# A change to a kernel

A Trainium2 kernel in Tile for eight cores. Each change is traced through the code before it is run; then its result is given, and at the end why.

## The inputs

From the reference program:

~~~python
kernel_name = 'mk_hybrid_d1_jaxref_r8_1bcb6a'
~~~

The reference program's inputs, by name, type and shape, before any split over the cores:

~~~text
L0_attn_a_hidden_states: bfloat16 [4, 512, 256]
L0_attn_a_Wq: bfloat16 [256, 256]
L0_attn_a_bq: bfloat16 [256]
L0_attn_a_Wk: bfloat16 [256, 256]
L0_attn_a_bk: bfloat16 [256]
L0_attn_a_Wv: bfloat16 [256, 256]
L0_attn_a_bv: bfloat16 [256]
L0_attn_a_Wo: bfloat16 [256, 256]
L0_attn_a_bo: bfloat16 [256]
L0_attn_a_latent_keys: bfloat16 [64, 256]
L0_attn_b_Wq: bfloat16 [256, 256]
L0_attn_b_Wk: bfloat16 [256, 256]
L0_attn_b_Wv: bfloat16 [256, 256]
L0_attn_b_Wo: bfloat16 [256, 256]
L0_attn_b_Wg1: bfloat16 [8, 256]
L0_attn_b_Wg2: bfloat16 [256, 8]
L0_attn_b_o_norm_weight: bfloat16 [8]
L0_ffn_Wsh_up: bfloat16 [2, 256, 128]
L0_ffn_Wsh_down: bfloat16 [2, 128, 256]
L0_ffn_Wrt_up: bfloat16 [16, 256, 128]
L0_ffn_Wrt_down: bfloat16 [16, 128, 256]
L0_ffn_W_router: bfloat16 [256, 16]
~~~

## The kernel

This version passes the check below.

~~~python
import math
import numpy as np
import ml_dtypes
import concourse.bass as bass
from concourse import mybir
from concourse.replica_groups import get_cc_xor_peer_info
F32 = mybir.dt.float32
BF16 = mybir.dt.bfloat16
F16 = mybir.dt.float16
ALU = mybir.AluOpType
ACTF = mybir.ActivationFunctionType
AX = mybir.AxisListType
BIG = 1e30
MASK16 = 60000.0
SAFE = 28.0
N_EXP = 16
PTW = 768
OFF_A, OFF_B = 64, 576
Q_LO = (0, 64, 128, 192)
def input_shard_spec():
    return {"L0_attn_a_hidden_states": (("core_a", "core_b"), None, None)}
def _parity_tables():
    inv = 1.0 / 10000.0 ** (np.arange(0, 8, 2, dtype=np.float32) / np.float32(8))
    fut = np.zeros((2, 128, 2, 128), np.float32)
    rot = np.zeros((2, 128, 6, 16), np.float32)
    r = np.arange(128)
    def cs(chunk):
        pos = (chunk * 32 + r % 32).astype(np.float32)
        f = pos[:, None] * inv[None, :].astype(np.float32)
        c, s = np.cos(f), np.sin(f)
        return np.concatenate([c, c, -s, s], 1)
    for p in range(2):
        for t in range(2):
            chunk = 2 * (4 * t + r // 32) + p
            rot[p, :, t] = cs(chunk) * np.float32(1.0 / math.sqrt(8))
            for n in range(16):
                b, w = n // 4, n % 4
                kc = 2 * (2 * b + w % 2) + (p if w < 2 else 1 - p)
                fut[p, n, t] = np.where(kc == chunk, BIG, np.where(kc > chunk, -BIG, 0.0))
        for b in range(4):
            w = r // 32
            rot[p, :, 2 + b] = cs(2 * (2 * b + w % 2) + np.where(w < 2, p, 1 - p))
    return fut.reshape(2, 128, 256).astype(ml_dtypes.bfloat16), rot.reshape(2, 128, 96).astype(np.float16)
def _const_tables():
    r = np.arange(128)
    ident = np.eye(128, dtype=np.float32)
    tri = np.where(np.arange(64)[None, :] >= (r % 64)[:, None], 3.0e38, 0.0)
    ind = (r[:, None] // 32 == np.arange(4)[None, :]) / 32.0
    m8 = (r[:, None] // 16 == np.arange(8)[None, :]) * 1.0
    m16 = (r[:, None] // 8 == np.arange(16)[None, :]) * 1.0
    kc = np.zeros((128, 4, 24), np.float32)
    for b in range(4):
        kc[r, b, 4 * b + r // 32] = -MASK16
        kc[:, b, 16] = 256.0
    e0 = np.zeros((128, 128), np.float32)
    e0[0] = 1.0
    rsc = np.where((r % 32 >= 8) & (r % 32 < 24), MASK16, 1.0).astype(np.float32)[:, None]
    t16 = np.concatenate([ident, ind, kc.reshape(128, 96), e0], 1).astype(np.float16)
    pick = (r[:, None] == (np.arange(256) % 16)[None, :]) * 1.0
    tb = np.concatenate([ident, tri, m8, m16, pick], 1).astype(ml_dtypes.bfloat16)
    causal = np.zeros((128, 2, 512), np.float32)
    for t in range(2):
        for q in range(128):
            i = 4 * t + q // 32
            c0 = 128 * (i // 2) + 32 * (i % 2)
            causal[q, t, c0 + q % 32 + 1:c0 + 32] = -BIG
    return t16, tb, rsc, causal.astype(ml_dtypes.bfloat16)
def kernel(tc, ins, outs):
    from contextlib import ExitStack
    nc = tc.nc
    with ExitStack() as es:
        _body(tc, nc, ins, outs[0], es)
def _body(tc, nc, ins, out, es):
    V, S, G, T = nc.vector, nc.scalar, nc.gpsimd, nc.tensor
    W = {k.replace("L0_", ""): v for k, v in ins.items()}
    cpool = es.enter_context(tc.sbuf_pool(name="const", bufs=1))
    wpool = es.enter_context(tc.sbuf_pool(name="work", bufs=2))
    spool = es.enter_context(tc.sbuf_pool(name="small", bufs=4))
    mpool = es.enter_context(tc.sbuf_pool(name="mid", bufs=4))
    psum = es.enter_context(tc.psum_pool(name="psum", bufs=6))
    pacc = es.enter_context(tc.psum_pool(name="pacc", bufs=1))
    ET = mybir.EngineType
    def ct(shape, dt=BF16, name=None):
        return cpool.tile(shape, dt, name=name)
    def ps(shape, dt=F32, name="ps"):
        return psum.tile(shape, dt, tag="ps", name=name)
    prep_n = [0]
    def ps2(shape, dt=F32, name="psp"):
        prep_n[0] ^= 1
        return pacc.tile(shape, dt, tag=f"acc{prep_n[0]}", name=name)
    xown = ct([128, 2, 256], F16, name="xown")
    xpar = ct([128, 2, 256], F16, name="xpar")
    gath = [nc.dram_tensor(f"gathered{t}", [4, 256, 256], BF16) for t in range(2)]
    gview = [g.rearrange("b (i q s) d -> b q i s d", i=4, q=2, s=32) for g in gath]
    rank = nc.sync.snap(nc.sync.partition_id())
    par = nc.sync.snap(rank % 2)
    xin = ct([128, 2, 256], name="xin")
    xsrc = W["attn_a_hidden_states"][0].rearrange("(t i q s) d -> q t i s d", t=2, i=4, q=2, s=32)
    for t in range(2):
        nc.sync.dma_start(
            out=xin[:, t, :],
            in_=xsrc[bass.ds(par, 1), t].rearrange("q i s d -> (q i) s d"),
        )
    t16_np, tb_np, rsc_np, causal_np = _const_tables()
    fut_np, rot_np = _parity_tables()
    tb_d = nc.inline_tensor(tb_np, name="const_bf16")
    t16_d = nc.inline_tensor(t16_np, name="const_f16")
    rsc_d = nc.inline_tensor(rsc_np, name="const_f32")
    fut_d = nc.inline_tensor(fut_np, name="future_tables")
    rot_d = nc.inline_tensor(rot_np, name="rope_tables")
    tb = ct([128, tb_np.shape[1]], name="tb")
    t16 = ct([128, t16_np.shape[1]], F16, name="t16")
    rsc = ct([128, 1], F32, name="rsc")
    fut = ct([128, 2, 128], name="fut")
    rot = ct([128, 96], F16, name="rot")
    lat = ct([64, 256], name="lat")
    ident, tri, m8, m16, pick = tb[:, 0:128], tb[:, 128:192], tb[:, 192:200], tb[:, 200:216], tb[:, 216:472]
    ident16, ind = t16[:, 0:128], t16[:, 128:132]
    kconst = t16[:, 132:228].rearrange("p (b c) -> p b c", b=4)
    e0 = t16[:, 228:356]
    def load2(name, eng):
        t = ct([128, 2, 256], name="w_" + name)
        eng.dma_start(out=t[:], in_=W[name].rearrange("(t p) f -> p t f", p=128))
        return t
    nc.scalar.dma_start(out=tb[:], in_=tb_d[:])
    nc.scalar.dma_start(out=lat[:], in_=W["attn_a_latent_keys"][:, :])
    wq_a = load2("attn_a_Wq", nc.scalar)
    wo_a = load2("attn_a_Wo", nc.scalar)
    nc.sync.dma_start(out=t16[:], in_=t16_d[:])
    bqv = ct([128, 2, 2], name="bqv")
    nc.sync.dma_start(out=bqv[:, 0, :], in_=W["attn_a_bq"].rearrange("(t p) -> p t", p=128))
    wv_a = load2("attn_a_Wv", nc.sync)
    nc.sync.dma_start(out=bqv[:, 1, :], in_=W["attn_a_bv"].rearrange("(t p) -> p t", p=128))
    bo = ct([1, 256], name="bo")
    nc.sync.dma_start(out=bo[:], in_=W["attn_a_bo"].rearrange("(o f) -> o f", o=1))
    wr = ct([128, 2, 16], name="wr")
    nc.sync.dma_start(out=wr[:], in_=W["ffn_W_router"].rearrange("(p k) e -> p k e", k=2))
    wup = ct([128, 18, 2, 128], name="wup")
    wdn = ct([128, 18, 256], name="wdn")
    nc.sync.dma_start(out=wup[:, 0:2], in_=W["ffn_Wsh_up"].rearrange("e (p k) d -> p e k d", k=2))
    nc.sync.dma_start(out=wdn[:, 0:2], in_=W["ffn_Wsh_down"].rearrange("e p h -> p e h"))
    wq_b = load2("attn_b_Wq", nc.sync)
    wk_b = load2("attn_b_Wk", nc.sync)
    wv_b = load2("attn_b_Wv", nc.sync)
    wo_b = load2("attn_b_Wo", nc.sync)
    wg1 = ct([8, 256], name="wg1")
    nc.sync.dma_start(out=wg1[:], in_=W["attn_b_Wg1"][:, :])
    wg2 = ct([128, 2, 8], name="wg2")
    nc.sync.dma_start(out=wg2[:], in_=W["attn_b_Wg2"].rearrange("(t p) r -> p t r", p=128))
    for q in range(2):
        sl = slice(8 * q, 8 * q + 8)
        nc.sync.dma_start(out=wup[:, 2 + 8 * q:10 + 8 * q], in_=W["ffn_Wrt_up"][sl].rearrange("e (p k) d -> p e k d", k=2))
        nc.sync.dma_start(out=wdn[:, 2 + 8 * q:10 + 8 * q], in_=W["ffn_Wrt_down"][sl].rearrange("e p h -> p e h"))
    nc.sync.dma_start(out=rsc[:], in_=rsc_d[:])
    nc.sync.dma_start(out=fut[:], in_=fut_d[bass.ds(par, 1)].rearrange("q p (t c) -> (q p) t c", t=2))
    nc.sync.dma_start(out=rot[:], in_=rot_d[bass.ds(par, 1)].rearrange("q p f -> (q p) f"))
    causal_d = nc.inline_tensor(causal_np, name="causal_table")
    causal = ct([128, 2, 512], name="causal")
    nc.sync.dma_start(out=causal[:], in_=causal_d[:])
    onorm = ct([128, 8], name="onorm")
    nc.sync.dma_start(out=onorm[:], in_=W["attn_b_o_norm_weight"][:].partition_broadcast(128))
    cc = es.enter_context(tc.collective(replica_groups=[list(range(8))], shared_outs=[xpar[:], gath[0][:], gath[1][:]], sems=3))
    es.enter_context(tc.manual_schedule(engines={ET.PE, ET.Activation, ET.DVE, ET.Pool}))
    mhalf = ct([128, 16], F32, name="mhalf")
    V.memset(mhalf[:], -0.5)
    rows = ct([128, 256], F16, name="rows")
    V.memset(rows[:], 0.0)
    gpad = ct([128, 2, 128], F16, name="gpad")
    V.memset(gpad[:], 0.0)
    Vt = ct([128, 4, 32, 9], name="Vt")
    V.memset(Vt[:, :, :, 8:9], 1.0)
    dummy = ct([128, 1], F32, name="dummy")
    Qt = ct([128, 2, 32, 32], F16, name="Qt")
    Kt = ct([128, 4, 32, 32], F16, name="Kt")
    PT = ct([128, 32, PTW], name="PT")
    G.memset(Qt[:], 0.0)
    def key_consts(bs):
        for b in bs:
            G.tensor_copy(out=Kt[:, b, :, 8:32], in_=kconst[:, b].unsqueeze(1).to_broadcast([128, 32, 24]))
    def kslice(ap, k):
        return ap.rearrange("p (c k) -> p k c", k=2)[:, k]
    def tcols(t):
        return slice(t * 128, (t + 1) * 128)
    class LN:
        def __init__(self, src, t):
            self.src, self.t = src[:, t], t
        def bn(self):
            st = spool.tile([128, 6], F32, name="st")
            self.mv = spool.tile([128, 2], F32, name="mv")
            V.bn_stats(out=st[:], in_=self.src)
            self.st = st
        def fin(self):
            V.bn_aggr(out=self.mv[:], in_=self.st[:])
            self.rs = spool.tile([128, 1], F32, name="rs")
            V.tensor_scalar(out=self.rs[:], in0=self.mv[:, 1:2], scalar1=1e-5, scalar2=None, op0=ALU.add)
            G.tensor_tensor(out=self.rs[:], in0=self.rs[:], in1=mhalf[:, 0:1], op=ALU.pow)
        def stats(self):
            self.bn()
            self.fin()
        def norm(self):
            self.xn = wpool.tile([128, 256], F16, name="xn")
            V.tensor_scalar(
                out=self.xn[:], in0=self.src, scalar1=self.mv[:, 0:1], scalar2=self.rs[:], op0=ALU.subtract, op1=ALU.mult
            )
        def transpose(self):
            self.px = ps([128, 2, 128], F16)
            for k in range(2):
                T.transpose(self.px[:, k], kslice(self.xn[:], k), ident16)
        def put(self, dst):
            self.transpose()
            V.tensor_copy(out=dst, in_=self.px[:])
        def rest(self, dst):
            self.norm()
            self.put(dst)
    S.activation(dummy[:], mhalf[:, 0:1], ACTF.Exp)
    pt = ps([128, 2, 64], BF16)
    for j in range(2):
        T.transpose(pt[:, j], lat[:, j * 128:(j + 1) * 128], ident[0:64, 0:64])
    latT = ct([128, 2, 64], name="latT")
    V.tensor_copy(out=latT[:], in_=pt[:])
    latbd = ct([128, 2, 8, 64], name="latbd")
    for j in range(2):
        (V, G)[j].tensor_tensor(
            out=latbd[:, j],
            in0=latT[:, j].unsqueeze(1).to_broadcast([128, 8, 64]),
            in1=m8.unsqueeze(2).to_broadcast([128, 8, 64]),
            op=ALU.mult,
        )
    x1 = ct([128, 2, 256], F32, name="x1")
    xnT = ct([128, 2, 256], F16, name="xnT1")
    ln = [LN(xin, t) for t in range(2)]
    ln[0].stats()
    G.memset(PT[:, :, 0:64], 0.0)
    amat = ct([128, 2, 1024], F16, name="amat")
    for j in range(2):
        for k in range(2):
            pa = ps([128, 512])
            T.matmul(pa[:], lhsT=kslice(wq_a[:, j], k), rhs=latbd[:, j], start=True, stop=True)
            S.activation(amat[:, k, j * 512:(j + 1) * 512], pa[:], ACTF.Copy, scale=0.25)
    def transpose_w(w, strided, alloc=ps2):
        pw = alloc([128, 2, 256], BF16)
        for a in range(2):
            for o in range(2):
                src = kslice(w[:, o], a) if strided else w[:, o, a * 128:(a + 1) * 128]
                T.transpose(pw[:, a, o * 128:(o + 1) * 128], src, ident)
        return pw
    pwo = transpose_w(wo_a, False)
    woTa = ct([128, 2, 256], name="woTa")
    S.copy(out=woTa[:], in_=pwo[:])
    bqb = ct([128, 2, 128], name="bqb")
    V.tensor_scalar(
        out=bqb[:], in0=bqv[:, 0, :].unsqueeze(2).to_broadcast([128, 2, 128]), scalar1=0.25, scalar2=None, op0=ALU.mult
    )
    ln[0].rest(xnT[:, :, tcols(0)])
    ln[1].stats()
    G.memset(PT[:, :, 512:576], 0.0)
    ln[1].norm()
    w01 = [ct([128, 16, 64], F16, name=f"w01_{t}") for t in range(2)]
    exs = [ct([128, 16, 64], F16, name=f"ex_{t}") for t in range(2)]
    units = [(t, hh) for t in range(2) for hh in range(2)]
    pls, v8s, d4s, rcs = {}, {}, {}, {}
    def logits(t, hh):
        pl = pls[t, hh] = ps([128, 8, 64])
        for k in range(2):
            T.matmul(pl[:], lhsT=xnT[:, k, tcols(t)], rhs=amat[:, k, hh * 512:(hh + 1) * 512], start=(k == 0), stop=False)
        T.matmul(pl[:], lhsT=bqb[:, hh], rhs=latbd[:, hh], start=False, stop=True)
    def maxes(t, hh):
        pl = pls[t, hh]
        v8 = v8s[t, hh] = ct([128, 8, 8], F32, name=f"v8_{t}{hh}")
        for h in range(8):
            V.max(out=v8[:, h], in_=pl[:, h])
        nm = d4s[t, hh, 0] = ct([128, 8], F32, name=f"nm_{t}{hh}")
        V.tensor_scalar(out=nm[:], in0=v8[:, :, 0], scalar1=-1.0, scalar2=None, op0=ALU.mult)
        d4 = d4s[t, hh] = ct([128, 8, 4], F32, name=f"d4_{t}{hh}")
        V.tensor_tensor(out=d4[:], in0=v8[:, :, 0:4], in1=v8[:, :, 0:1].to_broadcast([128, 8, 4]), op=ALU.subtract)
    def exps(t, hh):
        d4, nm = d4s[t, hh], d4s[t, hh, 0]
        S.activation(d4[:], d4[:], ACTF.Exp)
        for h in range(8):
            S.activation(exs[t][:, hh * 8 + h], pls[t, hh][:, h], ACTF.Exp, bias=nm[:, h:h + 1])
    def mask(t, hh):
        hsl = slice(hh * 8, hh * 8 + 8)
        V.tensor_tensor(
            out=w01[t][:, hsl], in0=pls[t, hh][:], in1=v8s[t, hh][:, :, 3:4].to_broadcast([128, 8, 64]), op=ALU.is_ge
        )
        s4 = spool.tile([128, 8], F32, name="s4")
        rc = spool.tile([128, 8], F16, name="rc")
        V.tensor_reduce(out=s4[:], in_=d4s[t, hh][:], axis=AX.X, op=ALU.add)
        with nc.allow_low_precision("softmax weights are kept in fp16"):
            V.reciprocal(out=rc[:], in_=s4[:])
        G.tensor_tensor(
            out=w01[t][:, hsl], in0=w01[t][:, hsl], in1=rc[:].unsqueeze(2).to_broadcast([128, 8, 64]), op=ALU.mult
        )
    def weigh(t, hh):
        hsl = slice(hh * 8, hh * 8 + 8)
        V.tensor_tensor(out=exs[t][:, hsl], in0=exs[t][:, hsl], in1=w01[t][:, hsl], op=ALU.mult)
    wTs = [ct([128, 8, 128], F16, name=f"wT{t}") for t in range(2)]
    def wtrans(t, q):
        pq = ps([128, 4, 128], F16)
        for u in range(4):
            T.transpose(pq[:, u], exs[t][:, (4 * q + u) * 2:(4 * q + u) * 2 + 2, :], ident16)
        return pq
    def wcopy(t, q, pq):
        (S.copy if q == 0 else V.tensor_copy)(out=wTs[t][:, 4 * q:4 * q + 4], in_=pq[:])
    bmat = ct([128, 8, 256], F16, name="bmat")
    cmat = ct([128, 2, 256], F16, name="cmat")
    pos = {}
    def attn_out(t, q):
        if q == 0:
            pos[t] = ps([128, 256])
            for k in range(2):
                T.matmul(pos[t][:], lhsT=xnT[:, k, tcols(t)], rhs=cmat[:, k], start=(k == 0), stop=False)
            T.matmul(pos[t][:], lhsT=e0, rhs=rows[:], start=False, stop=False)
        for kt in range(4 * q, 4 * q + 4):
            T.matmul(pos[t][:], lhsT=wTs[t][:, kt], rhs=bmat[:, kt], start=False, stop=(kt == 7))
        if q:
            V.tensor_tensor(out=x1[:, t], in0=pos[t][:], in1=xin[:, t], op=ALU.add)
    def bpart(kk):
        pb = ps2([128, 2, 256])
        for u in range(2):
            kt = 2 * kk + u
            T.matmul(
                pb[:, u], lhsT=latbd[:, kt // 4, (kt % 4) * 2:(kt % 4) * 2 + 2, :], rhs=woTa[:, kt // 4],
                start=True, stop=True,
            )
        S.copy(out=bmat[:, 2 * kk:2 * kk + 2], in_=pb[:])
    wqg = ct([128, 2, 512], name="wqg")
    wkv = ct([128, 2, 512], name="wkv")
    woTb = ct([128, 2, 256], name="woTb")
    wg2T = ct([8, 256], name="wg2T")
    def prep(w, strided, dst, alloc=ps2):
        pw = transpose_w(w, strided, alloc)
        S.copy(out=dst, in_=pw[:])
    def gate_weights():
        pg = ps([8, 256], BF16)
        for o in range(2):
            T.transpose(pg[:, o * 128:(o + 1) * 128], wg2[:, o], ident)
        S.copy(out=wg2T[:], in_=pg[:])
        pg2 = ps([128, 2, 256])
        for k in range(2):
            T.matmul(pg2[:, k], lhsT=kslice(wg1[:], k), rhs=wg2T[:], start=True, stop=True)
        S.copy(out=wqg[:, :, 256:512], in_=pg2[:])
    def warm(n):
        if n:
            pw = ps([128, 512], name="warm")
            for _ in range(n):
                T.matmul(pw[:, 0:256], lhsT=ident, rhs=wup[:, 2], start=True, stop=True)
    logits(0, 0)
    ln[1].transpose()
    bpart(0)
    bpart(1)
    logits(0, 1)
    maxes(0, 0)
    exps(0, 0)
    V.tensor_copy(out=xnT[:, :, tcols(1)], in_=ln[1].px[:])
    bpart(2)
    bpart(3)
    logits(1, 0)
    maxes(0, 1)
    exps(0, 1)
    logits(1, 1)
    pcm = ps2([128, 2, 256])
    for k in range(2):
        for j in range(2):
            T.matmul(pcm[:, k], lhsT=kslice(wv_a[:, j], k), rhs=woTa[:, j], start=(j == 0), stop=(j == 1))
    S.copy(out=cmat[:], in_=pcm[:])
    pbr = ps2([1, 256])
    for j in range(2):
        T.matmul(pbr[:], lhsT=bqv[:, 1, j:j + 1], rhs=woTa[:, j], start=(j == 0), stop=(j == 1))
    mask(0, 0)
    maxes(1, 0)
    exps(1, 0)
    mask(0, 1)
    key_consts((0, 1))
    weigh(0, 0)
    pq = wtrans(0, 0)
    wcopy(0, 0, pq)
    maxes(1, 1)
    exps(1, 1)
    S.activation(dummy[:], exs[1][:, 15, 0:1], ACTF.Gelu)
    V.tensor_tensor(out=rows[0:1], in0=pbr[:], in1=bo[:], op=ALU.add)
    weigh(0, 1)
    pq = wtrans(0, 1)
    mask(1, 0)
    wcopy(0, 1, pq)
    attn_out(0, 0)
    mask(1, 1)
    key_consts((2, 3))
    weigh(1, 0)
    attn_out(0, 1)
    pq = wtrans(1, 0)
    wcopy(1, 0, pq)
    prep(wq_b, True, wqg[:, :, 0:256])
    ln = [LN(x1, t) for t in range(2)]
    weigh(1, 1)
    pq = wtrans(1, 1)
    wcopy(1, 1, pq)
    ln[0].stats()
    prep(wk_b, True, wkv[:, :, 0:256])
    attn_out(1, 0)
    attn_out(1, 1)
    flag = ct([1, 1], mybir.dt.int32, name="flag")
    bound = {}
    def gram():
        pgr = bound["p"] = ps([128, 4, 128])
        for i in range(4):
            w = (wqg, wkv)[i // 2][:, :, 128 * (i % 2):128 * (i % 2) + 128]
            for k in range(2):
                T.matmul(pgr[:, i], lhsT=w[:, k], rhs=w[:, k], start=(k == 0), stop=(k == 1))
    def magnitudes():
        mag = bound["a"] = wpool.tile([128, 4, 128], BF16, name="mag")
        S.activation(mag[:], bound["p"][:], ACTF.Abs)
    def row_sums():
        mag = bound["a"]
        prs = ps([128, 4, 16])
        for i in range(4):
            T.matmul(prs[:, i], lhsT=mag[:, i], rhs=m16, start=True, stop=True)
        bound["s"] = prs
    def decide():
        prs = bound["s"]
        mx = bound["m"] = spool.tile([128, 2], BF16, name="rowmax")
        V.tensor_reduce(out=mx[:], in_=prs[:].rearrange("p (w f) h -> p w (f h)", w=2), axis=AX.X, op=ALU.max)
        pt_ = ps([1, 2, 128], BF16, name="pbound")
        for i in range(2):
            T.transpose(pt_[:, i], bound["m"][:, i:i + 1], ident)
        top = spool.tile([1, 2], F32, name="top")
        V.tensor_reduce(out=top[:], in_=pt_[:], axis=AX.X, op=ALU.max)
        V.tensor_tensor(out=top[:, 0:1], in0=top[:, 0:1], in1=top[:, 1:2], op=ALU.mult)
        V.tensor_scalar(out=flag[:], in0=top[:, 0:1], scalar1=(SAFE * math.sqrt(8) / 256) ** 2, scalar2=None, op0=ALU.is_gt)
    def ffn(src, ln, emit, nw):
        xT = wpool.tile([128, 2, 256], F16, name="xT")
        gT = wpool.tile([128, 256], F16, name="gT")
        pr = ps([128, 2, 16], name="pr")
        r8 = spool.tile([128, 2, 8], F32, name="r8")
        th = spool.tile([128, 2, 16], F32, name="th")
        ln[1].bn()
        ln[0].norm()
        ln[1].fin()
        warm(nw[0])
        ln[0].put(xT[:, :, tcols(0)])
        warm(nw[3])
        for k in range(2):
            T.matmul(pr[:, 0], lhsT=xT[:, k, tcols(0)], rhs=wr[:, k], start=(k == 0), stop=(k == 1))
        warm(nw[1])
        ln[1].rest(xT[:, :, tcols(1)])
        warm(nw[2])
        for k in range(2):
            T.matmul(pr[:, 1], lhsT=xT[:, k, tcols(1)], rhs=wr[:, k], start=(k == 0), stop=(k == 1))
        mids = [None] * 9
        def up(i):
            pu = ps([128, 2, 256])
            for u in range(2):
                for k in range(2):
                    T.matmul(pu[:, u], lhsT=wup[:, 2 * i + u, k], rhs=xT[:, k], start=(k == 0), stop=(k == 1))
            mids[i] = cpool.tile([128, 2, 256], BF16, tag=f"mid_{i}", name=f"mid_{i}")
            S.activation(mids[i][:], pu[:], ACTF.Gelu)
        gates = {}
        def spread(i):
            gates[i] = mpool.tile([128, 2, 256], F16, name="gb")
            for u in range(2):
                V.stream_shuffle(out=gates[i][:, u].bitcast(F32), in_=gT[:].bitcast(F32), mask=[2 * i + u - 2] * 32)
        def weight(i, eng):
            eng.tensor_tensor(out=mids[i][:], in0=mids[i][:], in1=gates[i][:], op=ALU.mult)
        def down(i, t):
            for u in range(2):
                e = 2 * i + u
                T.matmul(acc[t][:], lhsT=mids[i][:, u, tcols(t)], rhs=wdn[:, e], start=(e == 0), stop=(e == 17))
        for t in range(2):
            V.max(out=r8[:, t], in_=pr[:, t])
        V.tensor_tensor(out=th[:], in0=pr[:], in1=r8[:, :, 0:1].to_broadcast([128, 2, 16]), op=ALU.subtract)
        S.activation(th[:], th[:], ACTF.Tanh, scale=0.5)
        top2 = spool.tile([128, 2, 16], F32, name="top2")
        re = spool.tile([128, 2, 16], F32, name="re")
        rsum = spool.tile([128, 2], F32, name="rsum")
        V.tensor_tensor(out=top2[:], in0=pr[:], in1=r8[:, :, 1:2].to_broadcast([128, 2, 16]), op=ALU.is_ge)
        V.tensor_scalar(out=re[:], in0=th[:], scalar1=-1.0, scalar2=1.0, op0=ALU.mult, op1=ALU.add)
        V.reciprocal(out=re[:], in_=re[:])
        V.scalar_tensor_tensor(out=re[:], in0=th[:], scalar=1.0, in1=re[:], op0=ALU.add, op1=ALU.mult)
        V.tensor_reduce(out=rsum[:], in_=re[:], axis=AX.X, op=ALU.add)
        V.tensor_tensor(out=top2[:], in0=top2[:], in1=re[:], op=ALU.mult)
        V.reciprocal(out=rsum[:], in_=rsum[:])
        V.tensor_tensor(
            out=gpad[:].rearrange("p t (q c) -> p t q c", q=4)[:, :, :, 0:16],
            in0=top2[:].unsqueeze(2).to_broadcast([128, 2, 4, 16]),
            in1=rsum[:].unsqueeze(2).unsqueeze(3).to_broadcast([128, 2, 4, 16]), op=ALU.mult,
        )
        acc = [pacc.tile([128, 256], F32, tag=f"acc{t}", name=f"acc{t}") for t in range(2)]
        for i in range(5):
            up(i)
        pg = ps([128, 256], F16)
        for t in range(2):
            T.transpose(pg[:, tcols(t)], gpad[:, t], ident16)
        V.tensor_copy(out=gT[:], in_=pg[:])
        for i in range(5, 9):
            up(i)
        for i in (1, 3, 5, 7):
            spread(i)
            spread(i + 1)
            weight(i, V)
            weight(i + 1, G if i < 5 else V)
        order = [(i, t) for i in range(4) for t in range(2)]
        order += [(4, 0), (5, 0), (6, 0), (4, 1), (7, 0), (8, 0)]
        order += [(i, 1) for i in range(5, 9)]
        for i, t in order:
            down(i, t)
            if (i, t) == (8, 0):
                emit(0, acc[0])
        emit(1, acc[1])
    x2 = ct([128, 2, 256], F32, name="x2")
    ln3 = []
    def emit1(t, a):
        V.tensor_tensor(out=x2[:, t], in0=a[:], in1=x1[:, t], op=ALU.add)
        ln3.append(LN(x2, t))
        ln3[t].bn()
        if t:
            ln3[0].norm()
        ln3[t].fin()
    ffn(x1, ln, emit1, nw=(2, 4, 3, 2))
    gram()
    gate_weights()
    magnitudes()
    prep(wv_b, True, wkv[:, :, 256:512], ps)
    for t in range(2):
        ln3[t].transpose()
        px = ln3[t].px
        if not t:
            ln3[1].norm()
        V.tensor_copy(out=xown[:, :, tcols(t)], in_=px[:])
    inc0 = 16
    for arm in tc.SwitchCoreId([mybir.EngineType.Pool], n=256):
        peer = get_cc_xor_peer_info(arm.logical, 1, node_id_4=arm.node_id_4)
        inc0 = bin(peer.peer_dma_mask).count("1")
        cc.remote_dma(
            xpar[:].rearrange("p k t -> p (k t)"), xown[:].rearrange("p k t -> p (k t)"),
            remote_sem=cc.sems[0], pid=peer.peer_pid, routing_id=peer.peer_routing_id, dma_engine_mask=peer.peer_dma_mask,
        )
    cc.wait_inc(cc.sems[0], inc0, acquire=[xpar[:]])
    qc = ct([128, 2, 256], F16, name="qc")
    kc = ct([128, 4, 256], F16, name="kc")
    sig = ct([128, 2, 256], F32, name="sig")
    def rope(pq, i, dst, cmp):
        raw = wpool.tile([128, 2, 32, 8], F16, name="raw")
        S.copy(out=raw[:].rearrange("p i h d -> p (i h d)"), in_=pq.rearrange("p i c -> p (i c)"))
        a = wpool.tile([128, 2, 32, 8], F16, name="ra")
        b = wpool.tile([128, 2, 32, 8], F16, name="rb")
        cs = rot[:, 16 * i:16 * i + 32].rearrange("p (i c) -> p i c", i=2)
        def tab(lo, hi):
            return cs[:, :, lo:hi].unsqueeze(2).to_broadcast([128, 2, 32, hi - lo])
        cv = cmp.rearrange("p i (h d) -> p i h d", d=8)
        V.tensor_tensor(out=a[:], in0=raw[:], in1=tab(0, 8), op=ALU.mult)
        V.tensor_tensor(out=b[:, :, :, 0:4], in0=raw[:, :, :, 4:8], in1=tab(8, 12), op=ALU.mult)
        V.tensor_tensor(out=b[:, :, :, 4:8], in0=raw[:, :, :, 0:4], in1=tab(12, 16), op=ALU.mult)
        V.tensor_tensor(out=cv, in0=a[:], in1=b[:], op=ALU.add)
        G.tensor_copy(out=dst, in_=cv)
    def project(src, w):
        pp = ps([128, 2, 256], name="pp")
        for i in range(2):
            for k in range(2):
                T.matmul(pp[:, i], lhsT=src(k, i), rhs=w(k), start=(k == 0), stop=(k == 1))
        return pp
    def half_project(pp, side, b, w):
        x = (xown, xpar)[side]
        for i in range(2):
            for k in range(2):
                T.matmul(
                    pp[64 * side:64 * side + 64, i], lhsT=x[:, k, 64 * (b + i):64 * (b + i) + 64], rhs=w(k),
                    start=(k == 0), stop=(k == 1),
                )
    def wk(k):
        return wkv[:, k, 0:256]
    def wv(k):
        return wkv[:, k, 256:512]
    qTc = ct([128, 2, 256], F16, name="qTc")
    pq = project(lambda k, i: xown[:, k, tcols(i)], lambda k: wqg[:, k, 0:256])
    rope(pq[:], 0, Qt[:, :, :, 0:8], qc[:])
    pks = [ps([128, 2, 256], name="pk0"), ps([128, 2, 256], name="pk1")]
    for j in range(2):
        half_project(pks[j], 0, 2 * j, wk)
    row_sums()
    pvs = [ps2([128, 2, 256], name="pv0"), ps2([128, 2, 256], name="pv1")]
    for j in range(2):
        half_project(pvs[j], 0, 2 * j, wv)
    pqc = ps([128, 2, 256], F16)
    for t in range(2):
        for f in range(2):
            T.transpose(pqc[:, f, tcols(t)], qc[:, t, 128 * f:128 * f + 128], ident16)
    S.copy(out=qTc[:], in_=pqc[:])
    decide()
    raws = []
    for j in range(2):
        half_project(pks[j], 1, 2 * j, wk)
        raw = wpool.tile([128, 2, 32, 8], F16, name="rawk")
        S.copy(out=raw[:].rearrange("p i h d -> p (i h d)"), in_=pks[j][:].rearrange("p i c -> p (i c)"))
        raws.append(raw)
    for j in range(2):
        half_project(pvs[j], 1, 2 * j, wv)
        S.copy(out=Vt[:, 2 * j:2 * j + 2, :, 0:8], in_=pvs[j][:].rearrange("p i (h d) -> p i h d", d=8))
    pgg = project(lambda k, i: xown[:, k, tcols(i)], lambda k: wqg[:, k, 256:512])
    S.activation(sig[:], pgg[:], ACTF.Tanh, scale=0.5)
    S.activation(dummy[:], sig[:, 1, 0:1], ACTF.Exp)
    pkm = pacc.tile([128, 2, 16], F32, tag="acc0", name="pkm")
    kbd = ct([128, 2, 16, 16], F16, name="kbd")
    pgts = [None, None]
    def rope_k(j, f, copy=G.tensor_copy):
        hs = slice(16 * f, 16 * f + 16)
        raw = raws[j]
        a = wpool.tile([128, 2, 16, 8], F16, name="ka")
        b = wpool.tile([128, 2, 16, 8], F16, name="kb")
        cs = rot[:, 32 + 32 * j:64 + 32 * j].rearrange("p (i c) -> p i c", i=2)
        def tab(lo, hi):
            return cs[:, :, lo:hi].unsqueeze(2).to_broadcast([128, 2, 16, hi - lo])
        V.tensor_tensor(out=a[:], in0=raw[:, :, hs], in1=tab(0, 8), op=ALU.mult)
        V.tensor_tensor(out=b[:, :, :, 0:4], in0=raw[:, :, hs, 4:8], in1=tab(8, 12), op=ALU.mult)
        V.tensor_tensor(out=b[:, :, :, 4:8], in0=raw[:, :, hs, 0:4], in1=tab(12, 16), op=ALU.mult)
        cv = kc[:, 2 * j:2 * j + 2, 128 * f:128 * f + 128].rearrange("p i (h d) -> p i h d", d=8)
        V.tensor_tensor(out=cv, in0=a[:], in1=b[:], op=ALU.add)
        copy(out=Kt[:, 2 * j:2 * j + 2, hs, 0:8], in_=cv)
    def kmean(f):
        for b in range(4):
            T.matmul(pkm[:, f, 4 * b:4 * b + 4], lhsT=kc[:, b, 128 * f:128 * f + 128], rhs=ind, start=True, stop=True)
    def block_diag(f):
        V.tensor_tensor(
            out=kbd[:, f], in0=pkm[:, f].unsqueeze(1).to_broadcast([128, 16, 16]),
            in1=m16.unsqueeze(2).to_broadcast([128, 16, 16]), op=ALU.mult,
        )
    def gate_future(f):
        if f:
            pgts[f] = pacc.tile([128, 2, 16, 16], F32, tag="acc1", name="pgt1")
        else:
            pgts[f] = ps([128, 2, 16, 16], name="pgt")
        for t in range(2):
            T.matmul(pgts[f][:, t], lhsT=fut[:, t], rhs=pick, start=(t == 0), stop=False)
    def gate_scores(f):
        for t in range(2):
            T.matmul(pgts[f][:, t], lhsT=qTc[:, f, tcols(t)], rhs=kbd[:, f], start=False, stop=(t == 1))
    KT = ct([128, 8, 512], F16, name="KT")
    QT = ct([128, 8, 256], F16, name="QT")
    g8 = ct([128, 2, 32, 8], F32, name="g8")
    thr = ct([128, 2, 32], F32, name="thr")
    gts = ct([128, 2, 16, 16], F32, name="gts")
    def gate_mask(src, h0, lo, n):
        hs = slice(lo, lo + n)
        for t in range(2):
            for h in range(lo, lo + n):
                V.max(out=g8[:, t, h], in_=src[:, t, h - h0])
        V.tensor_scalar(out=thr[:, :, hs], in0=g8[:, :, hs, 3], scalar1=-1e29, scalar2=None, op0=ALU.max)
        V.tensor_tensor(
            out=Qt[:, :, hs, 8:24], in0=src[:, :, lo - h0:lo - h0 + n],
            in1=thr[:, :, hs].unsqueeze(3).to_broadcast([128, 2, n, 16]), op=ALU.is_lt,
        )
    def gating(gp):
        gate_mask(pgts[0] if gp < 2 else gts, 16 * (gp // 2), 8 * gp, 8)
    def ktrans(gp, eng=None):
        pk = ps([128, 2, 512], F16, name="pk")
        for v in range(2):
            g = 2 * gp + v
            for b in range(4):
                T.transpose(pk[:, v, b * 128:(b + 1) * 128], Kt[:, b, 4 * g:4 * g + 4, :], ident16)
        (eng or (S.copy if gp < 2 else V.tensor_copy))(out=KT[:, 2 * gp:2 * gp + 2], in_=pk[:])
    def qtrans(gp, vs=(0, 1)):
        pq = ps([128, 2, 256], F16, name="pq")
        for v in vs:
            g = 2 * gp + v
            for t in range(2):
                T.transpose(pq[:, v, tcols(t)], Qt[:, t, 4 * g:4 * g + 4, :], ident16)
        n = len(vs)
        V.tensor_scalar(
            out=QT[:, 2 * gp + vs[0]:2 * gp + vs[0] + n], in0=pq[:, vs[0]:vs[0] + n], scalar1=rsc[:], scalar2=None, op0=ALU.mult
        )
    po = [pacc.tile([128, 32, 9], F32, tag=f"acc{t}", name=f"po{t}") for t in range(2)]
    def scores(p, between=None):
        g, j = 2 * (p // 2), 2 * (p % 2)
        rr = [slice(32 * (j + u), 32 * (j + u) + 32) for u in range(2)]
        sa = {(v, u): ps([128, 448], name="sa") for v in range(2) for u in range(2)}
        sb = [ps([128, 2, 192], name="sb") for u in range(2)]
        def mm(dst, v, u, k0, q0):
            T.matmul(dst, lhsT=KT[rr[u], g + v, k0:k0 + 128], rhs=QT[rr[u], g + v, q0:256], start=True, stop=True)
        for v in range(2):
            for u in range(2):
                mm(sa[v, u][:, 192:448], v, u, 0, 0)
            for u in range(2):
                mm(sa[v, u][:, 0:192], v, u, 128, 64)
            for u in range(2):
                S.activation(PT[:, 4 * (g + v) + j + u, 64:512], sa[v, u][:], ACTF.Exp)
            if between and not v:
                between()
        for v in range(2):
            for u in range(2):
                mm(sb[u][:, v, 64:192], v, u, 256, 128)
            for u in range(2):
                mm(sb[u][:, v, 0:64], v, u, 384, 192)
        for u in range(2):
            h0 = 4 * g + j + u
            hs = slice(h0, h0 + 5, 4)
            S.activation(PT[:, hs, 576:768], sb[u][:], ACTF.Exp)
    def mins(p):
        g, j = 2 * (p // 2), 2 * (p % 2)
        for u in range(2):
            h0 = 4 * g + j + u
            hs = slice(h0, h0 + 5, 4)
            w1 = PT[0:64, hs, 64:448].rearrange("p h (a c) -> p h a c", a=2)[:, :, :, 0:64]
            w2 = PT[0:64, hs, 576:704].rearrange("p h (a c) -> p h a c", a=2)
            for w in (w1, w2):
                V.tensor_tensor(
                    out=w, in0=w, in1=tri[0:64].unsqueeze(1).unsqueeze(1).to_broadcast([64, 2, 2, 64]), op=ALU.min
                )
    def pv(p):
        g, j = 2 * (p // 2), 2 * (p % 2)
        for h in (4 * g + j, 4 * g + j + 4, 4 * g + j + 1, 4 * g + j + 5):
            for t, o, b, st, sp in (
                (0, 0, 1, True, False), (0, 256, 0, False, True),
                (1, 128, 1, True, False), (1, 384, 0, False, False), (1, 512, 3, False, False), (1, 640, 2, False, True),
            ):
                T.matmul(po[t][:, h], lhsT=PT[:, h, o:o + 128], rhs=Vt[:, b, h], start=st, stop=sp)
    fin = ct([128, 2, 256], F16, name="fin")
    finT = ct([128, 2, 256], F16, name="finT")
    def epilogue(f, tail):
        hf = slice(16 * f, 16 * f + 16)
        fs = slice(128 * f, 128 * f + 128)
        mss, sqs, us = [], [], []
        for t in range(2):
            sq = wpool.tile([128, 16, 9], F32, name="sq")
            if tail:
                S.activation(sq[:], po[t][:, hf], ACTF.Square)
            else:
                oc = wpool.tile([128, 16, 9], F32, name="oc")
                V.tensor_copy(out=oc[:], in_=po[t][:, hf])
                G.tensor_tensor(out=sq[:], in0=oc[:], in1=oc[:], op=ALU.mult)
            sqs.append(sq)
        for t in range(2):
            sq = sqs[t]
            ms = spool.tile([128, 16], F32, name="ms")
            V.tensor_reduce(out=ms[:], in_=sq[:, :, 0:8], axis=AX.X, op=ALU.add)
            V.scalar_tensor_tensor(out=ms[:], in0=sq[:, :, 8], scalar=8e-6, in1=ms[:], op0=ALU.mult, op1=ALU.add)
            if tail:
                S.activation(ms[:], ms[:], ACTF.Sqrt, scale=0.5)
            else:
                V.tensor_scalar(out=ms[:], in0=ms[:], scalar1=0.5, scalar2=None, op0=ALU.mult)
                G.tensor_tensor(out=ms[:], in0=ms[:], in1=mhalf[:], op=ALU.pow)
            mss.append(ms)
        yield
        for t in range(2):
            u = wpool.tile([128, 16, 8], F32, name="u")
            V.tensor_tensor(
                out=u[:], in0=po[t][:, hf, 0:8], in1=sig[:, t, fs].rearrange("p (h d) -> p h d", d=8), op=ALU.mult
            )
            us.append(u)
        for t in range(2):
            ms = mss[t]
            if tail:
                V.reciprocal(out=ms[:], in_=ms[:])
            V.tensor_tensor(
                out=fin[:, t, fs].rearrange("p (h d) -> p h d", d=8), in0=us[t][:],
                in1=ms[:].unsqueeze(2).to_broadcast([128, 16, 8]), op=ALU.mult,
            )
        yield
        for t in range(2):
            pf = ps([128, 128], F16)
            T.transpose(pf[:], fin[:, t, fs], ident16)
            (S.copy if tail and t == 0 else V.tensor_copy)(out=finT[:, f, tcols(t)], in_=pf[:])
    def true_maxima():
        for j in range(2):
            rope_k(j, 1, V.tensor_copy)
        kmean(1)
        block_diag(1)
        for f in range(2):
            pg1 = ps([128, 2, 16, 16], name="pg1")
            for t in range(2):
                T.matmul(pg1[:, t], lhsT=fut[:, t], rhs=pick, start=True, stop=False)
                T.matmul(pg1[:, t], lhsT=qTc[:, f, tcols(t)], rhs=kbd[:, f], start=False, stop=True)
            V.tensor_copy(out=gts[:], in_=pg1[:])
            for gp in (2 * f, 2 * f + 1):
                gate_mask(gts, 16 * f, 8 * gp, 8)
                qtrans(gp)
        for gp in range(4):
            ktrans(gp, V.tensor_copy)
        rmax = ct([128, 2, 32], F32, name="rmax")
        for h in range(32):
            r = slice(32 * (h % 4), 32 * (h % 4) + 32)
            for t in range(2):
                pm = ps([128, 512], name="pm")
                T.matmul(pm[:], lhsT=ident, rhs=causal[:, t], start=True, stop=False)
                T.matmul(pm[:], lhsT=QT[r, h // 4, tcols(t)], rhs=KT[r, h // 4, :], start=False, stop=True)
                V.tensor_reduce(out=rmax[:, t, h:h + 1], in_=pm[:], axis=AX.X, op=ALU.max)
        V.tensor_scalar(out=Qt[:, :, :, 24], in0=rmax[:], scalar1=-1.0 / 256, scalar2=None, op0=ALU.mult)
    rope_k(0, 0)
    unsafe = nc.values_load(flag[0:1, 0:1], engines=(ET.PE, ET.DVE), min_val=0, max_val=1)
    rope_k(1, 0)
    kmean(0)
    block_diag(0)
    with tc.If(unsafe > 0):
        true_maxima()
    gate_future(0)
    gate_scores(0)
    ktrans(0)
    warm(7)
    gate_future(1)
    rope_k(0, 1)
    gate_mask(pgts[0], 0, 0, 4)
    qtrans(0, (0,))
    onb = onorm[:].unsqueeze(1).to_broadcast([128, 64, 8])
    sgv = sig[:].rearrange("p t (h d) -> p (t h) d", d=8)
    G.tensor_tensor(out=sgv, in0=sgv, in1=onb, op=ALU.mult)
    G.tensor_tensor(out=sgv, in0=sgv, in1=onb, op=ALU.add)
    def second_half():
        ktrans(1)
        warm(4)
        gate_mask(pgts[0], 0, 4, 4)
        qtrans(0, (1,))
    ep = epilogue(0, False)
    for p in range(8):
        scores(p, second_half if p == 0 else None)
        if p >= 2:
            pv(p - 2)
        if p == 0:
            gating(1)
        if p == 1:
            rope_k(1, 1)
            qtrans(1)
            kmean(1)
            block_diag(1)
            gate_scores(1)
            mins(0)
            V.tensor_copy(out=gts[:], in_=pgts[1][:])
        if p in (3, 5):
            qtrans(p // 2 + 1)
        if p > 1:
            mins(p - 1)
        if p in (2, 4):
            gating(p // 2 + 1)
            ktrans(1 + p // 2)
        if p == 5:
            next(ep)
    pw = transpose_w(wo_b, False, ps)
    V.tensor_copy(out=woTb[:], in_=pw[:])
    for _ in ep:
        pass
    mins(7)
    S.activation(dummy[:], PT[:, 31, 767:768], ACTF.Sqrt)
    pv(6)
    pv(7)
    ep = epilogue(1, True)
    for _ in ep:
        pass
    S.activation(dummy[:], mhalf[:, 0:1], ACTF.Gelu)
    x3 = ct([128, 2, 256], F32, name="x3")
    ln5 = []
    for t in range(2):
        pw = ps([128, 256])
        for f in range(2):
            T.matmul(pw[:], lhsT=finT[:, f, tcols(t)], rhs=woTb[:, f], start=(f == 0), stop=(f == 1))
        V.tensor_tensor(out=x3[:, t], in0=pw[:], in1=x2[:, t], op=ALU.add)
        ln5.append(LN(x3, t))
        if t == 0:
            ln5[t].stats()
    x4 = ct([128, 2, 256], name="x4")
    def emit2(t, a):
        V.tensor_tensor(out=x4[:, t], in0=a[:], in1=x3[:, t], op=ALU.add)
        for arm in tc.SwitchCoreId([mybir.EngineType.Pool], n=256):
            me = arm.logical % 8
            if me:
                peer = get_cc_xor_peer_info(arm.logical, me, node_id_4=arm.node_id_4)
                cc.remote_dma(
                    gview[t][me // 2, me % 2], x4[:, t],
                    remote_sem=cc.sems[1 + t], pid=peer.peer_pid, routing_id=peer.peer_routing_id,
                    dma_engine_mask=peer.peer_dma_mask,
                )
            else:
                n = 0
                for r in range(1, 8):
                    p = get_cc_xor_peer_info(arm.logical + r, r, node_id_4=arm.node_id_4)
                    n += bin(p.peer_dma_mask).count("1")
                cc.wait_inc(cc.sems[1 + t], n, acquire=[gath[t][:]])
    ffn(x3, ln5, emit2, nw=(10, 3, 2, 2))
    ov = out.rearrange("b (t i q s) d -> b q t i s d", t=2, i=4, q=2, s=32)
    with tc.If(rank < 1):
        for t in range(2):
            nc.sync.dma_start(out=ov[0, 0, t], in_=x4[:, t])
        for t in range(2):
            nc.sync.dma_start(out=out[1:4, 256 * t:256 * t + 256], in_=gath[t][1:4])
            nc.sync.dma_start(out=ov[0, 1, t], in_=gview[t][0, 1])
~~~

## The check

Each version is built for the chip and then run in the instruction-level simulator with its race detector on. The run must end, and the outputs must be finite and agree with the reference within bounds. A version can fail by a data race, a semaphore race, a deadlock, NaN or inf, wrong values, a read of memory that it has not written, or a refusal by the build. The simulator fills memory that was never written with NaN and refuses most reads of bytes that still belong to an earlier tile. Tile gives a tile its slot at its first write; tiles of one tag take their slots in the order in which the code first writes them, while other ready work may be reordered; a deadlock over slots is found when the kernel is built.

## Change 1, to the kernel above

~~~diff
--- before.py
+++ after.py
@@ -161,8 +161,8 @@
     nc.sync.dma_start(out=onorm[:], in_=W["attn_b_o_norm_weight"][:].partition_broadcast(128))
     cc = es.enter_context(tc.collective(replica_groups=[list(range(8))], shared_outs=[xpar[:], gath[0][:], gath[1][:]], sems=3))
     es.enter_context(tc.manual_schedule(engines={ET.PE, ET.Activation, ET.DVE, ET.Pool}))
-    mhalf = ct([128, 16], F32, name="mhalf")
-    V.memset(mhalf[:], -0.5)
+    epst = ct([128, 1], F32, name="epst")
+    V.memset(epst[:], 1e-5)
     rows = ct([128, 256], F16, name="rows")
     V.memset(rows[:], 0.0)
     gpad = ct([128, 2, 128], F16, name="gpad")
@@ -192,8 +192,8 @@
         def fin(self):
             V.bn_aggr(out=self.mv[:], in_=self.st[:])
             self.rs = spool.tile([128, 1], F32, name="rs")
-            V.tensor_scalar(out=self.rs[:], in0=self.mv[:, 1:2], scalar1=1e-5, scalar2=None, op0=ALU.add)
-            G.tensor_tensor(out=self.rs[:], in0=self.rs[:], in1=mhalf[:, 0:1], op=ALU.pow)
+            S.activation(self.rs[:], self.mv[:, 1:2], ACTF.Ln, bias=epst[:])
+            S.activation(self.rs[:], self.rs[:], ACTF.Exp, scale=-0.5)
         def stats(self):
             self.bn()
             self.fin()
@@ -212,7 +212,7 @@
         def rest(self, dst):
             self.norm()
             self.put(dst)
-    S.activation(dummy[:], mhalf[:, 0:1], ACTF.Exp)
+    S.activation(dummy[:], epst[:], ACTF.Ln)
     pt = ps([128, 2, 64], BF16)
     for j in range(2):
         T.transpose(pt[:, j], lat[:, j * 128:(j + 1) * 128], ident[0:64, 0:64])
@@ -377,7 +377,6 @@
     wcopy(0, 0, pq)
     maxes(1, 1)
     exps(1, 1)
-    S.activation(dummy[:], exs[1][:, 15, 0:1], ACTF.Gelu)
     V.tensor_tensor(out=rows[0:1], in0=pbr[:], in1=bo[:], op=ALU.add)
     weigh(0, 1)
     pq = wtrans(0, 1)
@@ -427,7 +426,7 @@
         V.tensor_reduce(out=top[:], in_=pt_[:], axis=AX.X, op=ALU.max)
         V.tensor_tensor(out=top[:, 0:1], in0=top[:, 0:1], in1=top[:, 1:2], op=ALU.mult)
         V.tensor_scalar(out=flag[:], in0=top[:, 0:1], scalar1=(SAFE * math.sqrt(8) / 256) ** 2, scalar2=None, op0=ALU.is_gt)
-    def ffn(src, ln, emit, nw):
+    def ffn(src, ln, emit, nw, after=None):
         xT = wpool.tile([128, 2, 256], F16, name="xT")
         gT = wpool.tile([128, 256], F16, name="gT")
         pr = ps([128, 2, 16], name="pr")
@@ -436,6 +435,7 @@
         ln[1].bn()
         ln[0].norm()
         ln[1].fin()
+        S.activation(dummy[:], ln[1].rs[:], ACTF.Gelu)
         warm(nw[0])
         ln[0].put(xT[:, :, tcols(0)])
         warm(nw[3])
@@ -493,6 +493,8 @@
         V.tensor_copy(out=gT[:], in_=pg[:])
         for i in range(5, 9):
             up(i)
+        if after:
+            after()
         for i in (1, 3, 5, 7):
             spread(i)
             spread(i + 1)
@@ -515,7 +517,7 @@
         if t:
             ln3[0].norm()
         ln3[t].fin()
-    ffn(x1, ln, emit1, nw=(2, 4, 3, 2))
+    ffn(x1, ln, emit1, nw=(2, 4, 3, 2), after=lambda: S.activation(dummy[:], epst[:], ACTF.Ln))
     gram()
     gate_weights()
     magnitudes()
@@ -573,6 +575,7 @@
     qTc = ct([128, 2, 256], F16, name="qTc")
     pq = project(lambda k, i: xown[:, k, tcols(i)], lambda k: wqg[:, k, 0:256])
     rope(pq[:], 0, Qt[:, :, :, 0:8], qc[:])
+    S.activation(dummy[:], epst[:], ACTF.Gelu)
     pks = [ps([128, 2, 256], name="pk0"), ps([128, 2, 256], name="pk1")]
     for j in range(2):
         half_project(pks[j], 0, 2 * j, wk)
@@ -597,7 +600,7 @@
         S.copy(out=Vt[:, 2 * j:2 * j + 2, :, 0:8], in_=pvs[j][:].rearrange("p i (h d) -> p i h d", d=8))
     pgg = project(lambda k, i: xown[:, k, tcols(i)], lambda k: wqg[:, k, 256:512])
     S.activation(sig[:], pgg[:], ACTF.Tanh, scale=0.5)
-    S.activation(dummy[:], sig[:, 1, 0:1], ACTF.Exp)
+    S.activation(dummy[:], epst[:], ACTF.Ln)
     pkm = pacc.tile([128, 2, 16], F32, tag="acc0", name="pkm")
     kbd = ct([128, 2, 16, 16], F16, name="kbd")
     pgts = [None, None]
@@ -732,11 +735,8 @@
             ms = spool.tile([128, 16], F32, name="ms")
             V.tensor_reduce(out=ms[:], in_=sq[:, :, 0:8], axis=AX.X, op=ALU.add)
             V.scalar_tensor_tensor(out=ms[:], in0=sq[:, :, 8], scalar=8e-6, in1=ms[:], op0=ALU.mult, op1=ALU.add)
-            if tail:
-                S.activation(ms[:], ms[:], ACTF.Sqrt, scale=0.5)
-            else:
-                V.tensor_scalar(out=ms[:], in0=ms[:], scalar1=0.5, scalar2=None, op0=ALU.mult)
-                G.tensor_tensor(out=ms[:], in0=ms[:], in1=mhalf[:], op=ALU.pow)
+            S.activation(ms[:], ms[:], ACTF.Ln, scale=0.5)
+            S.activation(ms[:], ms[:], ACTF.Exp, scale=-0.5)
             mss.append(ms)
         yield
         for t in range(2):
@@ -747,8 +747,6 @@
             us.append(u)
         for t in range(2):
             ms = mss[t]
-            if tail:
-                V.reciprocal(out=ms[:], in_=ms[:])
             V.tensor_tensor(
                 out=fin[:, t, fs].rearrange("p (h d) -> p h d", d=8), in0=us[t][:],
                 in1=ms[:].unsqueeze(2).to_broadcast([128, 16, 8]), op=ALU.mult,
@@ -810,8 +808,6 @@
     ep = epilogue(0, False)
     for p in range(8):
         scores(p, second_half if p == 0 else None)
-        if p >= 2:
-            pv(p - 2)
         if p == 0:
             gating(1)
         if p == 1:
@@ -819,30 +815,33 @@
             qtrans(1)
             kmean(1)
             block_diag(1)
+            mins(0)
+        if p == 2:
             gate_scores(1)
-            mins(0)
             V.tensor_copy(out=gts[:], in_=pgts[1][:])
+        if p in (2, 4):
+            ktrans(1 + p // 2)
+            gating(p // 2 + 1)
         if p in (3, 5):
             qtrans(p // 2 + 1)
+        for q in ((), (), (), (0,), (1,), (2,), (3, 4), (5,))[p]:
+            pv(q)
         if p > 1:
             mins(p - 1)
-        if p in (2, 4):
-            gating(p // 2 + 1)
-            ktrans(1 + p // 2)
-        if p == 5:
+        if p == 6:
             next(ep)
+        if p == 7:
+            next(ep)
+    mins(7)
     pw = transpose_w(wo_b, False, ps)
     V.tensor_copy(out=woTb[:], in_=pw[:])
     for _ in ep:
         pass
-    mins(7)
-    S.activation(dummy[:], PT[:, 31, 767:768], ACTF.Sqrt)
     pv(6)
     pv(7)
     ep = epilogue(1, True)
     for _ in ep:
         pass
-    S.activation(dummy[:], mhalf[:, 0:1], ACTF.Gelu)
     x3 = ct([128, 2, 256], F32, name="x3")
     ln5 = []
     for t in range(2):
~~~

### Trace

1. The hunks in order:
   - `mhalf` [128,16] becomes `epst` [128,1] F32, set to 1e-5.
   - `LN.fin` takes Ln then Exp on ScalarE in place of a VectorE add and a GpSimd pow. It touches tag `rs`.
   - The first dummy becomes Ln of `epst`.
   - The Gelu dummy after `exps(1, 1)` goes.
   - `ffn` gains `after` and a Gelu dummy that reads `ln[1].rs`. The first call passes a lambda.
   - A Gelu dummy follows `rope`, and the Exp dummy after `sig` becomes Ln.
   - `epilogue` takes Ln and Exp for both values of `tail`, and its reciprocal goes.
   - In the main loop `pv` is delayed, `gate_scores(1)` and the `gts` copy move to p=2, and `ktrans` goes before `gating`. The epilogue steps move to p=6 and p=7, and `mins(7)` moves up. PSUM tags `acc0`, `acc1` and `ps` are touched.
   - The late Sqrt and Gelu dummies go.

2. Does a use of `mhalf` survive? The old uses were the memset, `fin`, the Exp dummy, the epilogue pow and the last Gelu dummy. All five lines are replaced or deleted. `epst` is written by `V.memset(epst[:], 1e-5)` before the first dummy and before `ln[0].stats()`. The lambda and the later dummies read that same constant tile, which nothing rewrites.

3. Are the new ScalarE operands legal? `S.activation(self.rs[:], self.mv[:, 1:2], ACTF.Ln, bias=epst[:])` has a [128,1] fp32 SBUF input and a [128,1] pointer bias. The Trainium skill's ScalarE page (Activation LUTs) gives `func(scale * in + bias)` with exactly such a bias, so the result is ln(var + 1e-5). The second line gives exp(-0.5·ln(var + 1e-5)), which is the old power -0.5. The variance is not negative, so the argument is at least about 1e-5 and Ln stays finite.

4. The second activation reads `rs`, which the first wrote on the same engine. Is it ordered? Both go through the tile `rs`, so the read-after-write is recorded from tile accesses and the needed wait is emitted. The norm on VectorE reads `rs` afterwards through the same tile. Closed by `scalar2=self.rs[:]`.

5. Epilogue value: the old tail took 1/sqrt(0.5·ms) and the old first half took (0.5·ms)^-0.5. The new lines give exp(-0.5·ln(0.5·ms)) for both. With the reciprocal removed, `in1=ms[:]...` multiplies by the inverse root once in each half. Is ms positive? `scalar=8e-6` times the squared denominator is added, and the denominator is a sum of exponentials in column 8 of `Vt`, set to 1. It is therefore above zero. Very large scores are handled by `unsafe`, which subtracts the maxima. At a score near 28 the square is about 1e24, finite in fp32. How Ln behaves at such extreme arguments the Trainium skill does not say; ordinary scores stay far below.

6. Table switching: the dummies only move table loads. Ln and Exp share one set, and the ScalarE page states that a load is placed before each activation that needs one. A removed dummy leaves no value missing, because `dummy` is never read.

7. Can ScalarE's new place in the chain make a cycle? First LN: `ln[0].stats()` stands before the `amat` copies. ScalarE waits there for `bn_aggr`, which needs `xin` and earlier VectorE work; `latT` needs only the transposes into `pt`. None of this needs an `amat` copy.
   For x1, `ln[0].stats()` follows `attn_out(0, 1)`, whose last line writes `x1[:, 0]`. For ln[1], `bn` inside `ffn` follows `attn_out(1, 1)`. In `emit1` the bn_aggr for t=0 follows `acc[0]`, whose matmuls need Gelus issued earlier on ScalarE. Every dependency points backward in the code.
   The Gelu dummy on `ln[1].rs` comes after `ln[1].fin()`, in the second `ffn` too, where `ln5[1]` gets its statistics.

8. Small pools: `rs`, `mv` and `st` have 4 slots and two live LNs at a time, as allocation order is unchanged. `ms` uses two tiles in each epilogue out of 4. `oc`, `sq` and `u` use two of 2, and the first epilogue ends before the second starts.

9. Loop, PSUM slots: `pgts[1]` holds the single slot of `acc1`, which `po[1]` needs. Trips:
   - p=0: `scores(0)`, `gating(1)`.
   - p=1: `rope_k(1, 1)`, `qtrans(1)`, `kmean(1)`, `block_diag(1)`, `mins(0)`. The last read of `pkm` is here, so `acc0` can be released.
   - p=2: `gate_scores(1)`, then `V.tensor_copy(out=gts[:], in_=pgts[1][:])`, the last read of `pgts[1]`. Then `ktrans(2)`, `gating(2)`, `mins(1)`.
   - p=3: `qtrans(2)`, `pv(0)`, the first write of `po`, after both releases.
   With the old pv(0) at p=2 the later gate scores would have met a slot cycle; the tuple `((), (), (), (0,), ...)` closes that.

10. Is the open accumulation in `pgts[1]` disturbed by the extra trip? `gate_future(1)` starts it, t=0 with `start`, and `gate_scores(1)` adds at p=2. Its [2,16,16] fp32 fill one bank of 2048 bytes, and `acc1` has no other user until p=3. The PSUM page clears bits only in the written bank and quadrants, so the score matmuls in other banks leave its bits alone.

11. Are K and Q ready for each score? `scores(4)` and `scores(5)` use g=4,5: `ktrans(2)` at p=2 and `qtrans(2)` at p=3. `scores(6)` and `scores(7)` use g=6,7: `ktrans(3)` and `gating(3)` at p=4 and `qtrans(3)` at p=5. Heads 16–31 of `Kt` are complete after `rope_k(1, 1)` at p=1. `gating(2)` follows the `gts` copy on the same trip.

12. Does each pv see clamped weights? pv(0) at p=3 follows mins(0) at p=1; pv(1) at 4 follows mins(1) at 2; pv(2) at 5 follows mins(2) at 3. At p=6, pv(3) and pv(4) follow mins(3) at 4 and mins(4) at 5. pv(5) at 7 follows mins(5) at 6. mins(6) is at p=7 and `mins(7)` follows the loop, both before pv(6) and pv(7). All eight run once.

13. The first half of the epilogue needs heads 0–15, produced by pv(0)–pv(3). The first `next(ep)` is at p=6 after pv(3) and pv(4). The second, at p=7, writes `fin`, and the `for _ in ep` remainder transposes it. Could VectorE's `po` reads collide with pv(5), pv(6) in the same bank? Tile serializes two engines on one bank of a tensor. pv(5) touches other heads, and a start matmul clears bits, not data.

14. `ps` slots: `scores` reads each of its six tiles inside itself, `ktrans` and `qtrans` read theirs at once, and `pgts[0]` is still last read at p=0 by `gating(1)`. Moved calls never leave a `ps` tile waiting across later allocations. `transpose_w(wo_b, False, ps)` and `pf` are copied directly. No cycle.

15. No fault survives. The riskiest access is the first write of `po[1]` into the slot of `pgts[1]`, closed by the `gts` copy at p=2 ahead of pv(0) at p=3. A remaining small risk is Ln/Exp rounding shifting a close routing choice, or Ln on an extreme argument. The forecast is a pass.

Verdict before the run: it passes the check (chance of passing: 90 in 100).

### Result

The version passed the check.

## Why change 1 passed

A near version produced NaN or inf:

~~~text
concourse.bass_interp.WorkerFailure: Worker process crashed during simulation: 1 (exit code 1), 2 (exit code 1)
Worker 1 raised bass_rust.NonfiniteError: dt.float32@sig_1002_set+256:[[512, 128], [1, 1]]_acted has 67 nan elements, 52.34375%
(The other workers' errors are in this exception's `raised`, and on stderr.)
~~~

From that version to this one:

~~~diff
--- before.py
+++ after.py
@@ -601,5 +601,5 @@
     pgg = project(lambda k, i: xown[:, k, tcols(i)], lambda k: wqg[:, k, 256:512])
     S.activation(sig[:], pgg[:], ACTF.Tanh, scale=0.5)
-    S.activation(dummy[:], sig[:, 1, 0:1], ACTF.Ln)
+    S.activation(dummy[:], epst[:], ACTF.Ln)
     pkm = pacc.tile([128, 2, 16], F32, tag="acc0", name="pkm")
     kbd = ct([128, 2, 16, 16], F16, name="kbd")
~~~

The place most easily broken is the new table preload after the Tanh, because Ln is defined only for positive arguments, and the simulator faults a non-finite result of an activation even in a scratch tile whose value is never used.

The near version read `sig[:, 1, 0:1]`, which `S.activation(sig[:], pgg[:], ACTF.Tanh, scale=0.5)` has just filled with values of either sign. Its message names `sig_1002_set+256:[[512, 128], [1, 1]]`, the column at offset 256 of a 512-element row, over 128 partitions, and 67 NaN. That is 67/128 = 52.34375%, likely the partitions whose Tanh was negative. In the kernel before the change the same read fed `ACTF.Exp`, which is finite for Tanh's range; the function protected it there.

Here `S.activation(dummy[:], epst[:], ACTF.Ln)` reads a column that `V.memset(epst[:], 1e-5)` fills and nothing rewrites, so the result is about -11.5. The other Ln uses have positive arguments too: the variance with `bias=epst[:]`, and `ms`, to which the squared denominator is added with factor 8e-6.

The rule comes from the message and the code: a preload dummy's input must lie in the function's domain.

On a chip. No chip run of this version is shown, and a pass in the simulator leaves that open.

The trace in hindsight. The forecast was right. Steps 2 and 3 come nearest to the decisive risk: step 2 finds that the lambda and later dummies read `epst`, and step 3 keeps the LN argument positive. No step asks whether a dummy's own Ln argument must be positive; step 6 treats the dummies as table loads whose value is never read, which is true but leaves the domain untested. Step 5's doubt about Ln at extreme arguments is not settled, since nothing printed shows that the checked inputs reach them. The rounding doubt in step 15 is settled for the checked inputs. The cycle that step 9 foresees for the old `pv` position was not run.

To carry over. When a table-preload dummy changes its activation function, check that its input lies in the new function's domain: a signed Tanh output that was safe for Exp gives NaN under Ln, even if the dummy is never read.
